# A change to a kernel

A Trainium2 kernel in raw Bass. Each change is traced through the code before it is run; then its result is given, and at the end why.

## The inputs

From the reference program:

~~~python
kernel_name = 'mk_conv_attn_hybrid_d2_conv_nchw128_1d9f73'
~~~

The reference program's inputs, by name, type and shape:

~~~text
x: float32 [4, 128, 64, 64]
L0_conv_pe: float32 [4096, 128]
L0_conv_norm_g: float32 [128]
L0_conv_norm_b: float32 [128]
L0_conv_conv1_w: float32 [128, 1, 3, 3]
L0_conv_conv1_b: float32 [128]
L0_conv_ca1_w: float32 [32, 128]
L0_conv_ca2_w: float32 [128, 32]
L0_conv_conv2_w: float32 [128, 1, 3, 3]
L0_conv_conv2_b: float32 [128]
L0_conv_head_w: float32 [1, 128]
L0_conv_head_b: float32 [1]
L0_conv_in_proj_w: float32 [512, 128]
L0_conv_conv1d_w: float32 [256, 4]
L0_conv_conv1d_b: float32 [256]
L0_conv_x_proj_w: float32 [40, 256]
L0_conv_dt_proj_w: float32 [256, 8]
L0_conv_dt_proj_b: float32 [256]
L0_conv_A_log: float32 [256, 16]
L0_conv_D: float32 [256]
L0_conv_out_proj_w: float32 [128, 256]
L1_attn_W_qkv: float32 [128, 384]
L1_attn_W_out: float32 [128, 128]
L1_attn_b_out: float32 [128]
L1_ffn_router_w: float32 [128, 8]
L1_ffn_router_b: float32 [8]
L1_ffn_expert_w: float32 [8, 128, 128]
L1_ffn_expert_b: float32 [8, 128]
~~~

## The kernel

This version passes the check below. Parts that the changes do not touch are left out, as marked.

~~~python
import numpy as np
import concourse.bass as bass
from concourse import mybir
from contextlib import ExitStack
F32, BF16, F16, I32 = mybir.dt.float32, mybir.dt.bfloat16, mybir.dt.float16, mybir.dt.int32
ALU, ACT, AX = mybir.AluOpType, mybir.ActivationFunctionType, mybir.AxisListType
B, C, H, W = 4, 128, 64, 64
L = H * W
PS = 4
NP_ = (H // PS) * (W // PS)
TT = NP_ // 128
OFF = PS * PS
NT = TT * OFF
DI, DS, DR, DC = 2 * C, 16, C // 16, 4
HD = DI // 128
CH = 512
# ... lines 17 to 23 left out
ARENA = 44032
class Chain:
    def __init__(self, eng, sem):
        self.eng, self.sem, self.n = eng, sem, 0
# ... lines 28 to 31 left out
class Kernel:
    def __init__(self, nc, ctx, ins, out, batches=B):
        self.nc, self.ctx, self.ins, self.out, self.batches = nc, ctx, ins, out, batches
        self.sems = {}
        self.sem("stored")
        def sb(name, shape, dt=F32):
            return ctx.enter_context(nc.sbuf_tensor(name, shape, dt))
        self.ident = sb("ident", [128, 128])
        self.group = sb("group", [128, 32, 4])
        self.wz = sb("wz", [128, DI])
        self.wx = sb("wx", [128, DI])
        self.taps = sb("taps", [128, HD, DC])
        self.xpw = sb("xpw", [128, HD, 128])
        self.dtw = sb("dtw", [128, DI])
        self.sel = sb("sel", [128, 32, 128], BF16)
        self.pick = sb("pick", [128, 2, HEADS, 128], F16)
        self.outw = sb("outw", [128, HD, C])
        self.wqkv = sb("wqkv", [128, 3 * C])
        self.wout = sb("wout", [128, C])
        self.expw = sb("expw", [128, NE, C])
        self.expb = sb("expb", [128, 4, C])
        self.routw = sb("routw", [128, 32])
        self.dmat = sb("dmat", [128, HD, 128])
        self.iota = sb("iota", [128, NP_], BF16)
        self.lower = sb("lower", [128, TT, NP_], BF16)
        self.rowmask = sb("rowmask", [128, NCH, 32], BF16)
        self.hwin = sb("hwin", [128, 33])
        self.owin = sb("owin", [128, 33])
        self.ca1 = sb("ca1", [128, C // 4])
        self.ca2 = sb("ca2", [C // 4, C])
        self.ones = sb("ones", [128, 128])
        self.cols = sb("cols", [128, 64])
        self.convw = sb("convw", [128, 2, 9])
        self.amat = sb("amat", [128, HD, DS])
        self.rtb = sb("rtb", [128, NE])
        self.rank8 = sb("rank8", [128, NE])
        self.perm = sb("perm", [128, TT, NP_])
        self.permt = sb("permt", [128, TT, NP_])
        self.hlast = sb("hlast", [128, DS, HD, 1])
        self.small = sb("small", [128, 160])
        self.flag = sb("flag", [1, 1], I32)
        self.R = sb("arena", [128, ARENA])
        self.ps = ctx.enter_context(nc.psum_tensor("ps", [128, 8 * CH], F32))
    def sem(self, name):
        if name not in self.sems:
            self.sems[name] = self.ctx.enter_context(self.nc.semaphore(name))
        return self.sems[name]
    def clear(self, but=0):
# ... lines 80 to 89 left out
    def bank(self, n, cols=CH, at=0):
        return self.ps[:, n * CH + at:n * CH + at + cols]
    def at(self, off, n):
        return self.R[:, off:off + n]
C_B1, C_B2, C_G, C_NB, C_HB, C_CB, C_DTB, C_D, C_ONE, C_BO = 0, 1, 2, 3, 4, 5, 7, 9, 11, 12
# ... lines 95 to 100 left out
    at = (t * PS + y) * n
    return tiles[:, at:at + n].rearrange("p (x h w) -> p x h w", x=PS, w=W // PS)
def setup(k):
    nc, w = k.nc, k.ins
    loaded, zeroed, built = k.sem("weights_loaded"), k.sem("zeroed"), k.sem("masks_built")
    pieces = []
    def col(name, at):
        return (k.cols[:, at:at + 1], w[name].rearrange("(p a) -> p a", a=1))
    pieces += [col("L0_conv_conv1_b", C_B1), col("L0_conv_conv2_b", C_B2), col("L0_conv_norm_g", C_G), col("L0_conv_norm_b", C_NB), col("L1_attn_b_out", C_BO)]
    for n, at in (("L0_conv_conv1d_b", C_CB), ("L0_conv_dt_proj_b", C_DTB), ("L0_conv_D", C_D)):
        for h in range(HD):
            pieces.append((k.cols[:, at + h:at + h + 1], w[n][h * 128:(h + 1) * 128].rearrange("(p a) -> p a", a=1)))
    pieces.append((k.cols[:, C_HB:C_HB + 1], w["L0_conv_head_b"].partition_broadcast(128)))
    pieces.append((k.convw[:, 0, :], w["L0_conv_conv1_w"].rearrange("c a y x -> c (a y x)")))
    pieces.append((k.convw[:, 1, :], w["L0_conv_conv2_w"].rearrange("c a y x -> c (a y x)")))
    pieces.append((k.wx[:, :], w["in_projT"][:, 0:DI]))
    pieces.append((k.wz[:, :], w["in_projT"][:, DI:2 * DI]))
    pieces.append((k.taps[:, :, :], w["L0_conv_conv1d_w"].rearrange("(h p) k -> p h k", h=HD)))
    pieces.append((k.outw[:, :, :], w["out_projT"].rearrange("(h p) c -> p h c", h=HD)))
    pieces.append((k.wqkv[:, :], w["L1_attn_W_qkv"]))
    pieces.append((k.wout[:, :], w["L1_attn_W_out"]))
    pieces.append((k.rtb[:, :], w["L1_ffn_router_b"].partition_broadcast(128)))
    pieces.append((k.expw[:, :, :], w["L1_ffn_expert_w"].rearrange("e d c -> d e c")))
    pieces.append((k.ca1[:, :], w["ca1T"]))
    pieces.append((k.ca2[:, :], w["ca2T"]))
    pieces.append((k.amat[:, :, :], w["L0_conv_A_log"].rearrange("(h p) s -> p h s", h=HD)))
    late = [(k.hwin[:, 1:2], w["L0_conv_head_w"].rearrange("a c -> c a"))]
    for g in range(3):
        for h in range(HD):
            late.append((k.xpw[:, h, 32 * g:32 * g + 32], w["x_projT"][h * 128:(h + 1) * 128, DR:DR + 2 * DS]))
    for h in range(HD):
        late.append((k.xpw[:, h, 96:96 + DR], w["x_projT"][h * 128:(h + 1) * 128, 0:DR]))
    late.append((k.dtw[96:96 + DR, :], w["dt_projT"]))
# ... lines 134 to 136 left out
    total = 16 * (len(pieces) + len(late))
    with nc.Block() as block:
        @block.sync
        def _(sp):
            sp.sem_inc(k.sem("stored"), 32)
            for dst, src in pieces:
# ... lines 143 to 148 left out
        def _(pool):
            step = Chain(pool, built)
            step(pool.memset(k.ident[:, :], 0.0))
            step(pool.affine_select(out=k.ident[:, :], in_=k.ident[:, :], compare_op=ALU.not_equal, fill=1.0,
# ... lines 153 to 158 left out
            step(pool.memset(k.sel[:, :, :], 0.0))
            for g in range(3):
                v = k.sel[32 * g:32 * g + 32, :, :]
# ... lines 162 to 180 left out
            step(pool.memset(k.cols[:, C_ONE:C_ONE + 1], 1.0))
        @block.vector
        def _(dve):
            for t in (k.hwin[:, :], k.xpw[:, :, :], k.dtw[:, :], k.expb[:, :, :], k.small[:, :], k.routw[:, :]):
                dve.memset(t, 0.0).then_inc(zeroed, 1)
        @block.scalar
        def _(act):
            step = Chain(act, k.sem("a_made"))
            act.wait_ge(loaded, total)
            step(act.activation(k.amat[:, :, :], k.amat[:, :, :], ACT.Exp))
            step(act.mul(k.amat[:, :, :], k.amat[:, :, :], -1.0))
            act.wait_ge(built, 2)
            for h in range(HD):
                step(act.mul(k.dmat[:, h, :], k.ident[:, :], k.cols[:, C_D + h:C_D + h + 1]))
    k.clear(but=1)
X_AT, PAD1_AT, PAD2_AT, FEAT_AT, SQ_AT, XT_AT, PE_AT, X1_AT, XP_AT, DIAG_AT = 39936, 4096, 8704, 13312, 17408, 21504, 25600, 29696, 33800, 37896
def score_and_sort(k, b):
# ... lines 198 to 203 left out
    S = k.small
# ... lines 205 to 233 left out
    with nc.Block() as block:
# ... lines 235 to 244 left out
        def _(pool):
# ... lines 246 to 249 left out
            for t in range(TT):
                for y in range(PS):
                    pool.tensor_scalar(patch_tiles(xp, t, y), patch_order(x, t, y), gm, rstd, ALU.subtract, ALU.mult)\
                        .then_inc(k.sem("patches_ready"), 1)
        @block.vector
        def _(dve):
            step = Chain(dve, vch)
            for n in range(2):
                for t in range(PT):
                    dve.tensor_scalar(diag[:, n, t, :], k.ident[:, :], k.convw[:, n, t:t + 1], None, ALU.mult).then_inc(diag_s, 1)
# ... lines 260 to 263 left out
            dve.scalar_tensor_tensor(g2[:, 1:2], mv[:, 0:1], mv[:, 0:1], mv[:, 1:2], ALU.mult, ALU.add).then_inc(gn_in, 1)
            dve.wait_ge(gn_sum, 1)
            step(dve.tensor_copy(gm, k.bank(0, 1)))
            step(dve.tensor_tensor(t0, gm, gm, ALU.mult))
# ... lines 268 to 271 left out
            step(dve.tensor_tensor(t1, rstd, rstd, ALU.mult))
            step(dve.tensor_tensor(t1, t1, t0, ALU.mult))
            step(dve.tensor_scalar(t1, t1, -0.5, 1.5, ALU.mult, ALU.add))
            step(dve.tensor_tensor(rstd, rstd, t1, ALU.mult))
            dve.wait_ge(border, 4)
            dve.tensor_scalar(inner[0], x.rearrange("p (h w) -> p h w", w=W), gm, rstd, ALU.subtract, ALU.mult).then_inc(xn, 1)
            def taps(i, g):
                dve.wait_ge(conv, NG * i + g + 1)
                for j in range(PT, 9):
                    if j > PT:
                        dve.wait_ge(taps_s, (NG * i + g) * (9 - PT) + (j - PT))
                    ins = dve.scalar_tensor_tensor(group(feat, g), tap(i, g, j), k.convw[:, i, j:j + 1],
                                                   group(k.ps, pair(i, g)) if j == PT else group(feat, g), ALU.mult, ALU.add)
# ... lines 285 to 290 left out
            step(dve.scalar_tensor_tensor(rows[1], rows[0], -1.0 / C, rows[0], ALU.mult, ALU.mult))
# ... lines 292 to 295 left out
            dve.tensor_scalar(ctot, ctot, 1.0 / L, None, ALU.mult).then_inc(csm, 1)
# ... lines 297 to 315 left out
            step(dve.tensor_scalar(rows[3], rows[3], 0.3, None, ALU.mult))
            step(dve.scalar_tensor_tensor(rows[4], rows[2], 0.7, rows[3], ALU.mult, ALU.add))
# ... lines 318 to 320 left out
            dve.scalar_tensor_tensor(bd, rows[0][:, 0:32].unsqueeze(1).broadcast_to([128, NCH, 32]), 1.0 / OFF,
                                     k.rowmask[:, :, :], ALU.mult, ALU.mult).then_inc(bd_s, 1)
            dve.wait_ge(std, 1)
            step(dve.reciprocal(rs, rs))
            for i in range(NT):
                dve.tensor_scalar(xt[:, i * 128:(i + 1) * 128], xt[:, i * 128:(i + 1) * 128], tmv[:, i, 0:1], rs[:, i:i + 1],
                                  ALU.subtract, ALU.mult).then_inc(nrm, 1)
            dve.wait_ge(bc, 1)
            step(dve.tensor_copy(smb, k.bank(3, NP_)))
            for t in range(TT):
                step(dve.scalar_tensor_tensor(junk[:, 0:128], smb[:, 128 * t:128 * t + 128], 1.0, k.ident[:, :],
                                              ALU.mult, ALU.mult, accum_out=colv[:, t:t + 1]))
                step(dve.scalar_tensor_tensor(junk, smb, colv[:, t:t + 1], k.lower[:, t, :], ALU.is_equal, ALU.mult))
# ... lines 334 to 339 left out
        def _(act):
# ... lines 341 to 345 left out
            for g in range(NG):
                act.wait_ge(taps_s, (g + 1) * (9 - PT))
                act.activation(pad[1][:, 1 + RG * g:1 + RG * g + RG, 1:W + 1], group(feat, g), ACT.Gelu,
                               bias=k.cols[:, C_B1:C_B1 + 1], accum_out=csum[:, g:g + 1]).then_inc(gelu[0], 1)
# ... lines 350 to 352 left out
            for g in range(NG):
                act.wait_ge(taps_s, (NG + g + 1) * (9 - PT))
                act.activation(group(feat, g), group(feat, g), ACT.Gelu, scale=ca, bias=k.cols[:, C_B2:C_B2 + 1]).then_inc(gelu[1], 1)
            act.wait_ge(head, 1)
            act.wait_ge(stored, 32)
            act.activation(rows[2], k.bank(6), ACT.Sigmoid, bias=k.cols[:, C_HB:C_HB + 1]).then_inc(sigs, 1)
            act.wait_ge(pv, 1)
            act.activation(rows[3], rows[1], ACT.Sigmoid, scale=10.0 / (C - 1)).then_inc(sigs, 1)
            act.wait_ge(xtr, 1)
            act.activation(rs, rs, ACT.Sqrt).then_inc(std, 1)
            for g in range(OFF // 2):
                act.wait_ge(pmm, g + 1)
                act.activation(x1v[:, 2 * g:2 * g + 2, :], k.bank(g).rearrange("p (o s) -> p o s", o=2), ACT.Identity,
                               bias=k.cols[:, C_NB:C_NB + 1], scale=k.cols[:, C_G:C_G + 1]).then_inc(k.sem("x1_ready"), 1)
        @block.tensor
        def _(pe):
# ... lines 369 to 398 left out
            pe.matmul(k.bank(6, 1)[0:C // 4, :], k.ca1[:, :], ctot, start=True, stop=True).then_inc(hmm, 1)
            taps(1, 2)
            pe.wait_ge(hre, 1)
            pe.matmul(k.bank(7, 1), k.ca2[:, :], hid, start=True, stop=True).then_inc(amm, 1)
            taps(1, 3)
            def token_tiles(g):
                if g < 6:
                    pe.wait_ge(taps_s, (2 * NG - 3 + g // 2) * (9 - PT) + 1)
                else:
                    pe.wait_ge(k.sem("tokens_embedded"), g - 5)
                pe.wait_ge(k.sem("patches_ready"), g + 1)
                for i in range(4):
                    at = g * CH + 128 * i
                    last = pe.transpose(k.bank(token_bank[g], 128, 128 * i), xp[:, at:at + 128], k.ident[:, :])
                last.then_inc(tr, 1)
            for g in range(6):
                token_tiles(g)
            pe.wait_ge(gelu[1], NG)
            over_channels(k.bank(6), k.hwin, lambda n: feat[:, n * CH:(n + 1) * CH]).then_inc(head, 1)
            token_tiles(6)
            token_tiles(7)
            pe.wait_ge(bd_s, 1)
            pe.matmul(k.bank(3, NP_), k.ones[:, :], bd.rearrange("p n q -> p (n q)"), start=True, stop=True).then_inc(bc, 1)
            for t in range(TT):
                pe.wait_ge(pm, t + 1)
                for u in range(TT):
                    last = pe.transpose(k.bank(7, 128, NP_ * u + 128 * t), k.perm[:, t, 128 * u:128 * u + 128], k.ident[:, :])
            last.then_inc(pt, 1)
            pe.wait_ge(nrm, NT)
            for o in range(0, OFF, 2):
                if o == OFF - 2:
                    pe.wait_ge(k.sem("permt_ready"), 1)
                for oo in (o, o + 1):
                    for t in range(TT):
                        last = pe.matmul(k.bank(o // 2, NP_, (oo % 2) * NP_), xt[:, (t * OFF + oo) * 128:(t * OFF + oo + 1) * 128],
                                         k.perm[:, t, :], start=t == 0, stop=t == TT - 1)
                last.then_inc(pmm, 1)
    k.clear()
XC_AT, SZ_AT, DBC_AT, XI_AT = 0, 8192, 16384, 20480
STEPS_AT = 33792
# ... lines 439 to 446 stand in the diff
            return k.at(at[0] - cols, cols)
        self.dt, self.u = [take(HD * CH) for _ in range(2)], [take(HD * CH) for _ in range(2)]
        self.ab, self.onep, self.rx = take(HD * CH), take(HD * CH), take(HD * CH)
        self.rest = self.onep[:, 0:CH]
        self.pieces = [take(CH // 2).bitcast(BF16) for _ in range(2)]
        self.end = at[0]
        self.dbc = k.at(DBC_AT, L)
        self.xc = k.at(XC_AT, HD * L).rearrange("p (h n) -> p h n", h=HD)
        (self.dt_mm, self.ab_s, self.e_s, self.w_s, self.q_s, self.ln_s, self.rx_s, self.l1_s, self.dt_s, self.hi_s, self.mid_s,
         self.r_s, self.pc_s) = (k.sem(n) for n in (
# ... lines 457 to 477 stand in the diff
        act.wait_ge(self.e_s, c + 1)
        act.wait_ge(self.pc_s, c + 1)
        act.activation(self.onep, self.ab, ACT.Identity, bias=self.k.cols[:, C_ONE:C_ONE + 1]).then_inc(self.w_s, 1)
    def scalar_log(self, act, c):
        act.wait_ge(self.q_s, c + 1)
        act.activation(self.onep, self.onep, ACT.Ln).then_inc(self.ln_s, 1)
    def scalar_high(self, act, c, q):
        act.activation(self.pieces[q][0:96, :], self.dbc[0:96, cols_of(c)], ACT.Copy).then_inc(self.hi_s, 1)
    def scalar_middle(self, act, c, q):
        act.wait_ge(self.r_s, c + 1)
        act.activation(self.pieces[q][0:64, :], self.rest[0:64, :], ACT.Copy).then_inc(self.mid_s, 1)
    def vector_rounding(self, dve, c):
        dve.wait_ge(self.w_s, c + 1)
        dve.scalar_tensor_tensor(self.ab, self.onep, 1.0, self.ab, ALU.subtract, ALU.subtract).then_inc(self.q_s, 1)
    def pool_wait(self, pool, sem, value):
        pool.wait_ge(sem, value)
        pool.sem_inc(self.k.sem("pool_waits_met"), 1)
    def pool_remainder(self, pool, c, q):
        self.pool_wait(pool, self.hi_s, c + 1)
        pool.tensor_tensor(self.rest[0:64, :], self.dbc[0:64, cols_of(c)], self.pieces[q][0:64, :], ALU.subtract).then_inc(self.r_s, 1)
    def pool_low(self, pool, c, q):
        self.pool_wait(pool, self.mid_s, c + 1)
        pool.tensor_tensor(self.pieces[q][0:32, :], self.rest[0:32, :], self.pieces[q][0:32, :], ALU.subtract).then_inc(self.pc_s, 1)
    def pool_softplus(self, pool, c, q, part):
        if part == 0:
            self.pool_wait(pool, self.ln_s, c + 1)
            pool.tensor_tensor(self.onep, self.onep, self.ab, ALU.subtract).then_inc(self.l1_s, 1)
        if part == 1:
            self.pool_wait(pool, self.l1_s, c + 1)
            self.pool_wait(pool, self.rx_s, c * 2 + 2)
            pool.tensor_tensor(self.dt[q], self.onep, self.rx, ALU.add).then_inc(self.dt_s, 1)
        if part == 2:
# ... lines 510 to 516 stand in the diff
    sz = k.at(SZ_AT, HD * L).rearrange("p (h n) -> p h n", h=HD)
    dbc = k.at(DBC_AT, L)
    xi = k.at(XI_AT, HD * (DC - 1 + L)).rearrange("p (h n) -> p h n", h=HD)
    xi_mm, z_mm, xp_mm, xi_ev, z_ev, xp_ev, tap_s, xc_s = (k.sem(n) for n in (
        "xi_mm", "z_mm", "xproj_mm", "xi_ready", "z_ready", "dbc_ready", "taps_added", "xc_ready"))
    with nc.Block() as block:
        @block.tensor
        def _(pe):
            def xproj(c):
                pe.wait_ge(xc_s, c * HD + HD)
                pe.wait_ge(xp_ev, c + 1)
                for h in range(HD):
                    last = pe.matmul(k.bank(4), k.xpw[:, h, :], xc[:, h, cols_of(c)], start=h == 0, stop=h == HD - 1)
                last.then_inc(xp_mm, 1)
            def inproj(c):
                for h in range(HD):
                    pe.wait_ge(xi_ev, c * HD + (h + 1))
                    pe.matmul(k.bank(h), k.wx[:, h * 128:(h + 1) * 128], x1[:, cols_of(c)], start=True, stop=True).then_inc(xi_mm, 1)
                for h in range(HD):
                    pe.wait_ge(z_ev, c * HD + (h + 1))
                    pe.matmul(k.bank(2 + h), k.wz[:, h * 128:(h + 1) * 128], x1[:, cols_of(c)], start=True, stop=True).then_inc(z_mm, 1)
            inproj(0)
            for c in range(1, 4):
                inproj(c)
# ... lines 541 to 547 stand in the diff
            xproj(NCH - 1)
        @block.scalar
        def _(act):
            def keep_xi(c):
                for h in range(HD):
                    act.wait_ge(xi_mm, c * HD + (h + 1))
                    act.activation(xi[:, h, cols_of(c, CH, DC - 1)], k.bank(h), ACT.Copy).then_inc(xi_ev, 1)
            def silu_x(c):
                for h in range(HD):
                    act.wait_ge(tap_s, c * (HD * DC) + (HD * (DC - 1) + h + 1))
                    act.activation(xc[:, h, cols_of(c)], xc[:, h, cols_of(c)], ACT.Silu,
                                   bias=k.cols[:, C_CB + h:C_CB + h + 1]).then_inc(xc_s, 1)
            def silu_z(c):
                for h in range(HD):
                    act.wait_ge(z_mm, c * HD + (h + 1))
                    act.activation(sz[:, h, cols_of(c)], k.bank(2 + h), ACT.Silu).then_inc(z_ev, 1)
            def keep_dbc(c):
                act.wait_ge(xp_mm, c + 1)
                act.activation(dbc[:, cols_of(c)], k.bank(4), ACT.Copy).then_inc(xp_ev, 1)
            for s, n in ((xi_ev, HD), (z_ev, HD), (xp_ev, 1)):
                act.sem_inc(s, n)
            def body(c):
                keep_xi(c)
                silu_x(c - 1)
                silu_z(c)
                keep_dbc(c - 1)
            keep_xi(0)
            silu_z(0)
            body(1)
            act.wait_ge(xp_ev, 2)
            steps.scalar_high(act, 0, 0)
            body(2)
# ... lines 580 to 586 stand in the diff
                body(c)
            steps.scalar_log(act, 0)
            body(NCH - 2)
            body(NCH - 1)
            silu_x(NCH - 1)
            keep_dbc(NCH - 1)
        @block.vector
        def _(dve):
            def convolve(c):
                dve.wait_ge(xi_ev, c * HD + (2 * HD))
                for t in range(DC):
                    for h in range(HD):
                        src, w, out = xi[:, h, cols_of(c, CH, t)], k.taps[:, h, t:t + 1], xc[:, h, cols_of(c)]
                        if t == 0:
                            dve.tensor_scalar(out, src, w, None, ALU.mult).then_inc(tap_s, 1)
                        else:
                            dve.wait_ge(tap_s, c * (HD * DC) + (HD * (t - 1) + h + 1))
                            dve.scalar_tensor_tensor(out, src, w, out, ALU.mult, ALU.add).then_inc(tap_s, 1)
            dve.memset(xi[:, :, 0:DC - 1], 0.0).then_inc(k.sem("xi_pad"), 1)
            dve.wait_ge(k.sem("xi_pad"), 1)
            with dve.Fori(0, 5) as c:
                convolve(c)
            steps.vector_rounding(dve, 0)
            with dve.Fori(5, NCH) as c:
                convolve(c)
        @block.gpsimd
        def _(pool):
            for p in steps.pieces:
                pool.memset(p[96:128, :], 0.0).then_inc(k.sem("p_zero"), 1)
            steps.pool_remainder(pool, 0, 0)
            steps.pool_low(pool, 0, 0)
            for part in range(3):
                if part == 2:
                    steps.pool_wait(pool, xc_s, HD)
                steps.pool_softplus(pool, 0, 0, part)
    k.clear()
def cols_of(c, n=CH, at=0):
# ... lines 624 to 649 stand in the diff
        with eng.Fori(1, NCH // 2 - 1) as cc:
            for q in range(2):
                body(cc * 2 + q, q, True)
        body(NCH - 2, 0, True)
        body(NCH - 1, 1, False)
    def first(c):
        return isinstance(c, int) and c == 0
    with nc.Block() as block:
# ... lines 658 to 687 stand in the diff
        @block.scalar
        def _(act):
# ... lines 690 to 707 stand in the diff
                        steps.scalar_one_plus(act, c + 1)
                    if more and s == 10:
                        steps.scalar_log(act, c + 1)
            chunks(body, act)
        @block.gpsimd
        def _(pool):
            def wait(sem, value):
                steps.pool_wait(pool, sem, value)
            def body(c, q, more):
# ... lines 717 to 727 stand in the diff
                        steps.pool_low(pool, c + 1, 1 - q)
                    if more and s in (10, 11, 12):
                        steps.pool_softplus(pool, c + 1, 1 - q, (10, 11, 12).index(s))
# ... lines 731 to 737 stand in the diff
            def inject(c, q, s):
# ... lines 739 to 778 stand in the diff
            steps.credit_first(dve)
            chunks(body, dve)
            finish(NCH - 1)
    k.clear()
T_AT = 20480
def unsort(k, b):
    nc = k.nc
    y = k.at(SZ_AT, HD * L).rearrange("p (h n) -> p h n", h=HD)
    om, x, xp, t1 = k.at(DBC_AT, L), k.at(0, L), k.at(4096, L), k.at(T_AT, L)
    x_in, xp_s, o_mm, o_ev, t_mm = (k.sem(n) for n in ("x_in", "patches_ready", "outproj_mm", "outproj_read", "unsort_mm"))
    t_ev = k.sem("tokens_ready")
    with nc.Block() as block:
        @block.sync
        def _(sp):
            for i in range(4):
                sp.dma_start(x[:, i * 1024:(i + 1) * 1024], k.ins["x"][b, :, i * 1024:(i + 1) * 1024]).then_inc(x_in, 16)
        @block.gpsimd
        def _(pool):
            pool.wait_ge(x_in, 64)
            for t in range(TT):
                for r in range(PS):
                    pool.tensor_copy(patch_tiles(xp, t, r), patch_order(x, t, r)).then_inc(xp_s, 1)
        @block.tensor
        def _(pe):
            for i in range(NT):
                u, o = i // OFF, i % OFF
                for h in range(HD):
                    first = u * 128 * OFF + o
                    last = pe.matmul(k.ps[:, i * 128:(i + 1) * 128], y[:, h, first:first + 127 * OFF + 1:OFF], k.outw[:, h, :],
                                     start=h == 0, stop=h == HD - 1)
                if i % 4 == 3:
                    last.then_inc(o_mm, 1)
            pe.wait_ge(o_ev, NT // 4)
            for g in range(NT // 4):
                t, o4 = g // 4, g % 4
                for u in range(TT):
                    pe.matmul(k.bank(g), k.permt[:, u, t * 128:(t + 1) * 128], om[:, u * OFF * 128 + o4 * CH:u * OFF * 128 + (o4 + 1) * CH],
                              start=u == 0, stop=False)
                pe.wait_ge(xp_s, g + 1)
                for j in range(4):
                    last = pe.matmul(k.bank(g, 128, 128 * j), xp[:, g * CH + 128 * j:g * CH + 128 * j + 128], k.ident[:, :],
# ... lines 820 to 822 left out
        def _(act):
            for g in range(0, NT // 4):
                act.wait_ge(o_mm, g + 1)
                act.activation(om[:, g * CH:(g + 1) * CH], k.bank(g), ACT.Copy).then_inc(o_ev, 1)
# ... lines 827 to 839 left out
def normalize(k, dve, act, tn_at, x_at, eps):
    x, tn = k.at(x_at, L), k.at(tn_at, L)
    S = k.small
# ... lines 843 to 857 left out
    for i in range(NT):
        dve.tensor_scalar(tn[:, i * 128:(i + 1) * 128], x[:, i * 128:(i + 1) * 128], mv[:, i, 0:1], rs[:, i:i + 1],
                          ALU.subtract, ALU.mult).then_inc(tn_s, 1)
# ... lines 861 to 871 left out
def qkv(k):
# ... lines 873 to 882 left out
    S = k.small
# ... lines 884 to 889 left out
    with nc.Block() as block:
        @block.tensor
        def _(pe):
            for i in range(NT):
                pe.wait_ge(tn_s, i + 1)
                last = pe.transpose(k.ps[:, i * 128:(i + 1) * 128], tn[:, i * 128:(i + 1) * 128], k.ident[:, :])
# ... lines 896 to 920 left out
        def _(act):
# ... lines 922 to 925 left out
            for g in range(NG):
                act.wait_ge(tr, g + 1)
                act.activation(tnt[:, g * CH:(g + 1) * CH], k.bank(g), ACT.Copy).then_inc(tr_ev, 1)
            for m in (K_, Q_):
                for c in range(NCH):
                    act.wait_ge(mm, m * NCH + c + 1)
                    act.activation(full[m][:, c * CH:(c + 1) * CH], k.bank(c), ACT.Copy).then_inc(kept, 1)
# ... lines 933 to 937 left out
            for g in range(NG):
                act.wait_ge(vmm, g + 1)
                act.activation(v[:, g * CH:(g + 1) * CH], k.bank(g), ACT.Copy).then_inc(vev, 1)
            act.wait_ge(split_s, 3)
            for h in range(HEADS):
                act.wait_ge(q0_mm, h + 1)
                act.activation(qstack[:, h, 0:CH], k.bank(h), ACT.Copy).then_inc(k.sem("q0_stacked"), 1)
        @block.vector
        def _(dve):
            normalize(k, dve, None, TN_AT, T_AT, 1e-5)
            step = Chain(dve, k.sem("v_chain"))
            def split(m, a, b):
                step(dve.tensor_scalar(hi[m][:, a:b], full[m][:, a:b], sc[:, m:m + 1], None, ALU.mult))
                dve.scalar_tensor_tensor(lo[m][:, a:b], full[m][:, a:b], sc[:, m:m + 1], hi[m][:, a:b], ALU.mult, ALU.subtract)\
                    .then_inc(split_s, 1)
            for m in (K_, Q_):
# ... lines 954 to 963 left out
                step(dve.scalar_tensor_tensor(x, x, s, s, ALU.mult, ALU.mult))
                step(dve.tensor_scalar(s, s, SPLIT, None, ALU.mult))
# ... lines 966 to 971 left out
            dve.tensor_tensor(u, mx[:, 0:1], mx[:, 1:2], ALU.mult).then_inc(root_s, 1)
# ... lines 973 to 980 left out
def attend(k):
# ... lines 982 to 993 left out
    def summed(c, p):
        before, p = (0, p + NPAIR) if p < 0 else (NA, p)
        return c * NA + (before + sum(i // 2 not in direct for i in range(p + 1)))
    def tensor(pe):
# ... lines 998 to 1016 left out
        def body(c, first):
            for j in range(NJ):
                for a in range(2):
                    p = 2 * j + a
                    pe.wait_ge(exp_s, c * NPAIR + (p + (2 if p in (1, NPAIR - 1) else 1)))
                    for e in range(2):
                        h = 2 * a + e
                        last = pe.matmul(k.bank(2 * group[p] + e), ks[:, h, j * 128:(j + 1) * 128],
                                         qs[:, h, cols_of(c)], start=True, stop=True)
# ... lines 1026 to 1041 left out
    def scalar(act):
        act.sem_inc(exp_s, 3)
        k.ready_table(act, ACT.Exp, 1)
        with act.Fori(0, NCH) as c:
            for p in range(NPAIR):
# ... lines 1047 to 1049 left out
                act.activation(probs[p % 8], k.bank(2 * group[p], 2 * CH), ACT.Exp, scale=SCALE / SPLIT ** 2).then_inc(exp_s, 1)
    def vector(dve):
        dve.sem_inc(pv_s, 4)
        dve.sem_inc(acc_s, NA)
        dve.sem_inc(norm_s, 1)
        with dve.Fori(0, NCH) as c:
# ... lines 1056 to 1068 left out
            dve.tensor_tensor(ao[:, bass.ds(c * CH, CH)], k.bank(O), rl, ALU.mult).then_inc(norm_s, 1)
    return tensor, scalar, vector
def attend_guarded(k):
# ... lines 1072 to 1121 left out
    def scalar(act):
        with act.Fori(0, NCH) as c:
            for p in range(NPAIR):
                act.wait_ge(shift_s, c * NPAIR + (p + 1 + 3))
                act.activation(probs[p % 4], probs[p % 4], ACT.Exp, scale=SCALE / SPLIT ** 2).then_inc(exp_s, 1)
    def vector(dve):
        dve.sem_inc(mb_s, 1)
        dve.sem_inc(shift_s, 3)
        dve.sem_inc(pv_s, 2)
        dve.sem_inc(norm_s, 1)
        with dve.Fori(0, NCH) as c:
            for r in range(NR):
# ... lines 1134 to 1137 left out
                dve.tensor_scalar(diag, k.ident[:, :], mcol, None, ALU.mult).then_inc(diag_s, 1)
# ... lines 1139 to 1164 left out
            dve.tensor_tensor(ao[:, bass.ds(c * CH, CH)], k.bank(O), rl, ALU.mult).then_inc(norm_s, 1)
            dve.wait_ge(norm_s, c + 2)
    return tensor, scalar, vector
def attention_out(k):
# ... lines 1169 to 1171 left out
    with nc.Block() as block:
        @block.tensor
        def _(pe):
            for c in range(NCH):
                pe.matmul(k.bank(c), k.wout[:, :], ao[:, cols_of(c)], start=True, stop=True).then_inc(o_mm, 1)
            for g in range(NT // 4):
                pe.wait_ge(o_ev, g + 1)
                for i in range(4):
                    at = g * CH + 128 * i
                    last = pe.transpose(k.bank(g, 128, 128 * i), ot[:, at:at + 128], k.ident[:, :])
                last.then_inc(t_mm, 1)
        @block.scalar
        def _(act):
            for c in range(NCH):
                act.wait_ge(o_mm, c + 1)
                act.activation(ot[:, cols_of(c)], k.bank(c), ACT.Identity, bias=k.cols[:, C_BO:C_BO + 1]).then_inc(o_ev, 1)
# ... lines 1188 to 1228 left out
def ffn(k, b):
# ... lines 1230 to 1237 left out
    cols = k.at(E0 + 4096, 256)
    m1, m2, den = (cols[:, i * NT:(i + 1) * NT] for i in range(3))
# ... lines 1240 to 1247 left out
    def spread(col):
        return col.unsqueeze(2).broadcast_to([128, NT, NE])
    with nc.Block() as block:
        @block.tensor
        def _(pe):
            for i in range(NT):
                pe.wait_ge(tn_s, i + 1)
                last = pe.transpose(k.ps[:, i * 128:(i + 1) * 128], tn[:, i * 128:(i + 1) * 128], k.ident[:, :])
                if i % 4 == 3:
                    last.then_inc(tr, 1)
            for a in range(2):
                pe.wait_ge(tr_ev, 4 * a + 4)
                for q in range(4):
                    last = pe.matmul(k.bank(a)[32 * q:32 * q + 32, :], k.routw[:, :], tnt[:, cols_of(4 * a + q)],
                                     start=True, stop=True, tile_position=(0, 32 * q))
                last.then_inc(k.sem("logits_t"), 1)
            for a in range(2):
                pe.wait_ge(k.sem("logits_kept"), a + 1)
                for i in range(4):
                    last = pe.transpose(k.bank(2 + a, 128, 128 * i), lt[:, a * CH + 128 * i:a * CH + 128 * i + 128], k.ident[:, :])
            last.then_inc(lg, 1)
            def experts(i):
                for hb in range(2):
                    last = pe.matmul(k.bank(2 * pair(i) + hb), tnt[:, i * 128:(i + 1) * 128],
                                     k.expw[:, hb * 4:hb * 4 + 4, :].rearrange("p e c -> p (e c)"), start=True, stop=True)
# ... lines 1273 to 1277 left out
            for q in range(NT // 4):
                last = pe.transpose(k.bank(q // 4, 128, 128 * (q % 4)), gpad[:, 4 * q:4 * q + 4, :].rearrange("p i e -> p (i e)"), k.ident[:, :])
# ... lines 1280 to 1286 left out
            for g in range(NG):
                pe.wait_ge(ts, 2 * (4 * g + 4))
                for i in range(4):
                    at = g * CH + 128 * i
                    pe.matmul(k.bank(g, 128, 128 * i), k.expb[:, i, :], gt[:, g * 128:(g + 1) * 128], start=True, stop=False)
                    last = pe.matmul(k.bank(g, 128, 128 * i), t1[:, at:at + 128], k.ident[:, :], start=False, stop=True)
                last.then_inc(fm, 1)
        @block.scalar
        def _(act):
            normalize(k, None, act, TN_AT, T_AT, 1e-5)
            for g in range(NG):
                act.wait_ge(tr, g + 1)
                act.activation(tnt[:, g * CH:(g + 1) * CH], k.bank(g), ACT.Copy).then_inc(tr_ev, 1)
            for a in range(2):
                act.wait_ge(k.sem("logits_t"), a + 1)
                act.activation(lt[:, a * CH:(a + 1) * CH], k.bank(a), ACT.Copy).then_inc(k.sem("logits_kept"), 1)
            act.wait_ge(lc, 1)
            act.activation(small["ex"], small["tmp"], ACT.Exp).then_inc(ex_s, 1)
            act.wait_ge(gtm, 1)
            act.activation(gt, k.bank(0, 2 * CH), ACT.Copy).then_inc(gte, 1)
            for g in range(NG):
                act.wait_ge(fm, g + 1)
                act.activation(patch_order(img, g // PS, g % PS), k.bank(g).rearrange("p (x h w) -> p x h w", x=PS, w=W // PS), ACT.Copy).then_inc(fe, 1)
# ... lines 1310 to 1323 left out
        def _(dve):
# ... lines 1325 to 1332 left out
            step(dve.tensor_tensor(tmp, tmp, k.rtb[:, :].unsqueeze(1).broadcast_to([128, NT, NE]), ALU.add))
# ... lines 1334 to 1336 left out
            order = k.rank8[:, :].unsqueeze(1).broadcast_to([128, NT, NE])
            def first_max(src, top, onehot):
                step(dve.reduce_max(top, src, axis=AX.X))
                step(dve.tensor_tensor(c1, src, spread(top), ALU.is_equal))
                step(dve.tensor_tensor(c1, c1, order, ALU.mult))
# ... lines 1342 to 1344 left out
            step(dve.scalar_tensor_tensor(e2, oh1, -4.0, ex, ALU.mult, ALU.add))
# ... lines 1346 to 1349 left out
            step(dve.tensor_tensor(gate, gate, ex, ALU.mult))
            step(dve.tensor_tensor(gate, gate, spread(den), ALU.mult))
# ... lines 1352 to 1360 left out
            for i in range(NT):
# ... lines 1362 to 1364 left out
                dve.tensor_tensor(prod[i % 4], k.bank(2 * pair(i), 2 * CH).rearrange("p (e c) -> p e c", e=NE),
                                  gate[:, i, :].unsqueeze(2).broadcast_to([128, NE, C]), ALU.mult).then_inc(ml, 1)
# ... lines 1367 to 1378 left out
    k.clear(but=1)
# ... lines 1380 to 1399 left out
def kernel(**inputs):
# ... lines 1401 to 1408 left out
    ins = {n: nc.dram_tensor(n, a.shape, mybir.dt.from_np(a.dtype), kind="ExternalInput").ap() for n, a in arrays.items()}
    out = nc.dram_tensor("out", (B, C, L), F32, kind="ExternalOutput").ap()
# ... lines 1411 to 1413 left out
~~~

## The check

Each version is built for the chip and then run in the instruction-level simulator with its race detector on. The run must end, and the outputs must be finite and agree with the reference within bounds. A version can fail by a data race, a semaphore race, a deadlock, NaN or inf, wrong values, a read of memory that it has not written, or a refusal by the build. The simulator fills memory that was never written with NaN and refuses most reads of bytes that still belong to an earlier tile. The race detector takes semaphore waits and drains, with what follows from them, as order. Queue order serves between TensorE's matmuls and transposes, except in the row-tile case below; on another engine it does not order a compute instruction's write after an earlier compute instruction's read, whatever the distance. It also counts as data races, when nothing orders them, two engines on one PSUM bank and 32-partition quadrant, reads included; two matmuls from different row tiles of one tiling mode into one bank and quadrant; and two Pool instructions in which different Q7 cores both read or both write the same 16 partitions, the cores being counted from each operand's start partition. A wait on an engine's compute instruction covers its earlier compute instructions. Most reads of SBUF or PSUM bytes last written under another tensor's name are refused, padding included.

## Change 1, to the kernel above

~~~diff
--- before.py
+++ after.py
@@ -439,8 +439,8 @@
 def halves(t):
     return t.rearrange("p (h n) -> p h n", h=HD)
 class Steps:
-    def __init__(self, k, dt_bank):
-        self.k, self.dt_bank = k, dt_bank
+    def __init__(self, k, dt_banks):
+        self.k, self.dt_banks = k, dt_banks
         at = [STEPS_AT]
         def take(cols):
             at[0] += cols
@@ -457,21 +457,20 @@
              "dt_mm", "dt_abs", "dt_exp", "dt_onep", "dt_rest", "dt_ln", "dt_relu", "log1p", "dt_ready", "high_ready",
              "middle_ready", "remainder", "pieces_ready"))
     def credit_first(self, eng):
-        for s, n in ((self.dt_mm, 1), (self.ab_s, 2), (self.e_s, 1), (self.w_s, 1), (self.q_s, 1), (self.ln_s, 1), (self.rx_s, 2),
+        for s, n in ((self.dt_mm, HD), (self.ab_s, 2), (self.e_s, 1), (self.w_s, 1), (self.q_s, 1), (self.ln_s, 1), (self.rx_s, 2),
                      (self.l1_s, 1), (self.dt_s, 2), (self.hi_s, 1), (self.mid_s, 1), (self.r_s, 1), (self.pc_s, 1)):
             eng.sem_inc(s, n)
-    def tensor_dt(self, pe, c):
+    def tensor_dt(self, pe, c, h):
         k = self.k
-        for h in range(HD):
-            last = pe.matmul(k.bank(self.dt_bank + h), k.dtw[:, h * 128:(h + 1) * 128], self.dbc[:, cols_of(c)], start=True, stop=True)
-        last.then_inc(self.dt_mm, 1)
-    def scalar_abs_exp(self, act, c):
+        pe.matmul(k.bank(self.dt_banks[h]), k.dtw[:, h * 128:(h + 1) * 128], self.dbc[:, cols_of(c)], start=True, stop=True)\
+            .then_inc(self.dt_mm, 1)
+    def scalar_abs(self, act, c, h):
         k = self.k
-        act.wait_ge(self.dt_mm, c + 1)
-        for h in range(HD):
-            bank, bias = k.bank(self.dt_bank + h), k.cols[:, C_DTB + h:C_DTB + h + 1]
-            act.activation(halves(self.ab)[:, h, :], bank, ACT.Abs, bias=bias).then_inc(self.ab_s, 1)
-            act.activation(halves(self.rx)[:, h, :], bank, ACT.Relu, bias=bias).then_inc(self.rx_s, 1)
+        act.wait_ge(self.dt_mm, c * HD + (h + 1))
+        bank, bias = k.bank(self.dt_banks[h]), k.cols[:, C_DTB + h:C_DTB + h + 1]
+        act.activation(halves(self.ab)[:, h, :], bank, ACT.Abs, bias=bias).then_inc(self.ab_s, 1)
+        act.activation(halves(self.rx)[:, h, :], bank, ACT.Relu, bias=bias).then_inc(self.rx_s, 1)
+    def scalar_exp(self, act, c):
         act.wait_ge(self.ab_s, c * 2 + 2)
         act.activation(self.ab, self.ab, ACT.Exp, scale=-1.0).then_inc(self.e_s, 1)
     def scalar_one_plus(self, act, c):
@@ -510,7 +509,7 @@
             self.pool_wait(pool, self.dt_s, c * 2 + 1)
             pool.tensor_tensor(halves(self.u[q]), halves(self.dt[q]), self.xc[:, :, cols_of(c)], ALU.mult).then_inc(self.dt_s, 1)
 def project(k):
-    steps = Steps(k, 5)
+    steps = Steps(k, (5, 6))
     nc = k.nc
     x1 = k.at(X1_AT, L)
     xc = k.at(XC_AT, HD * L).rearrange("p (h n) -> p h n", h=HD)
@@ -541,7 +540,8 @@
                 xproj(c - 1)
                 if c == 2:
                     pe.wait_ge(xp_ev, 2)
-                    steps.tensor_dt(pe, 0)
+                    for h in range(HD):
+                        steps.tensor_dt(pe, 0, h)
             with pe.Fori(4, NCH) as c:
                 inproj(c)
                 xproj(c - 1)
@@ -580,7 +580,9 @@
             steps.scalar_middle(act, 0, 0)
             body(3)
             k.ready_table(act, ACT.Exp, 1)
-            steps.scalar_abs_exp(act, 0)
+            for h in range(HD):
+                steps.scalar_abs(act, 0, h)
+            steps.scalar_exp(act, 0)
             steps.scalar_one_plus(act, 0)
             k.ready_table(act, ACT.Silu, 2)
             with act.Fori(4, NCH - 2) as c:
@@ -624,26 +626,19 @@
     return slice(c * n + at, (c + 1) * n + at) if isinstance(c, int) else bass.ds(c * n + at, n)
 def scan(k):
     nc = k.nc
-    steps = Steps(k, 0)
+    B_BANK, C_BANK, DA_BANK, Y_BANK = 0, 1, 2, 6
+    steps = Steps(k, (C_BANK, C_BANK))
     xc = steps.xc
     sz = k.at(SZ_AT, HD * L).rearrange("p (h n) -> p h n", h=HD)
     low = [k.at(a, HD * CH) for a in range(DBC_AT + L, STEPS_AT, HD * CH)]
-    da, dbx, hb, g = low[0:4], low[4:6], low[6:10], low[10:13] + [k.at(steps.end, HD * CH)]
-    cs = [k.at(steps.end + HD * CH + i * CH, CH) for i in range(3)]
-    assert steps.end + HD * CH + 3 * CH <= ARENA
+    dbx, hb, g = low[0:2], low[2:6], low[6:10]
+    cs = [low[10 + i // 2][:, (i % 2) * CH:(i % 2 + 1) * CH] for i in range(4)]
+    assert steps.end <= ARENA
     dt, u, pieces, dt_s, rx_s, pc_s = steps.dt, steps.u, steps.pieces, steps.dt_s, steps.rx_s, steps.pc_s
-    b_mm, c_mm, y_mm, da_s, dbx_s, sc_s, hl_s, hp_s, hv_s, cs_s, fin_s = (k.sem(n) for n in (
-        "b_mm", "c_mm", "y_mm", "da_ready", "dbx_ready", "scan_done", "hlast_saved", "hc_gpsimd", "hc_vector", "c_copied",
-        "chunk_done"))
-    def pooled(s):
-        return s % 4 != 3
-    NP = sum(pooled(s) for s in range(DS))
-    NV = DS - NP
-    def count(kind, c, s):
-        n = NP if kind else NV
-        if s < 0:
-            return c * n + sum(pooled(i) == kind for i in range(s + DS + 1))
-        return c * n + (n + sum(pooled(i) == kind for i in range(s + 1)))
+    b_mm, c_mm, y_mm, da_s, dbx_s, sc_s, hl_s, hc_s, cs_s, fin_s = (k.sem(n) for n in (
+        "b_mm", "c_mm", "y_mm", "da_ready", "dbx_ready", "scan_done", "hlast_saved", "hc_ready", "c_copied", "chunk_done"))
+    def da(s, h):
+        return k.bank(DA_BANK + HD * (s % 2) + h)
     def chunks(body, eng):
         for q in range(2):
             body(q, q, True)
@@ -658,30 +653,31 @@
         @block.tensor
         def _(pe):
             def total(c, s):
-                pe.wait_ge(hp_s if pooled(s) else hv_s, count(pooled(s), c, s))
+                pe.wait_ge(hc_s, c * DS + (s + 1))
                 if s == 0:
                     pe.wait_ge(fin_s, c + 1)
                     for h in range(HD):
-                        pe.matmul(k.bank(6 + h), k.dmat[:, h, :], xc[:, h, cols_of(c)], start=True, stop=False)
+                        pe.matmul(k.bank(Y_BANK + h), k.dmat[:, h, :], xc[:, h, cols_of(c)], start=True, stop=False)
                 for h in range(HD):
-                    last = pe.matmul(k.bank(6 + h), k.ident[:, :], halves(g[s % 4])[:, h, :], start=False, stop=s == DS - 1)
+                    last = pe.matmul(k.bank(Y_BANK + h), k.ident[:, :], halves(g[s % 4])[:, h, :], start=False, stop=s == DS - 1)
                 last.then_inc(y_mm, 1)
             def body(c, q, more):
                 pe.wait_ge(pc_s, c + 1)
                 for s in range(DS):
                     n = c * DS + s
                     pe.wait_ge(dbx_s, n + 1)
-                    pe.matmul(k.bank(2 + s % 2), k.sel[:, s, :], pieces[q], start=True, stop=True).then_inc(b_mm, 1)
-                    kind = pooled((s - 2) % DS)
-                    pe.wait_ge(cs_s if kind else hv_s, count(kind, c, s - 2))
-                    pe.matmul(k.bank(4 + s % 2), k.sel[:, DS + s, :], pieces[q], start=True, stop=True).then_inc(c_mm, 1)
+                    pe.matmul(k.bank(B_BANK), k.sel[:, s, :], pieces[q], start=True, stop=True).then_inc(b_mm, 1)
+                    pe.wait_ge(cs_s, n + 1)
+                    if more and 1 <= s <= HD:
+                        pe.wait_ge(rx_s, c * HD + (s + HD))
+                    pe.matmul(k.bank(C_BANK), k.sel[:, DS + s, :], pieces[q], start=True, stop=True).then_inc(c_mm, 1)
                     if s >= 4:
                         total(c, s - 4)
                     elif not first(c):
                         total(c - 1, s - 4 + DS)
-                    if more and s == 0:
-                        pe.wait_ge(rx_s, c * 2 + 2)
-                        steps.tensor_dt(pe, c + 1)
+                    if more and s < HD:
+                        pe.wait_ge(cs_s, n + 2)
+                        steps.tensor_dt(pe, c + 1, s)
             chunks(body, pe)
             for s in range(DS - 4, DS):
                 total(NCH - 1, s)
@@ -690,18 +686,19 @@
             def body(c, q, more):
                 act.wait_ge(dt_s, c * 2 + 1)
                 for s in range(DS):
-                    act.wait_ge(sc_s, c * (2 * DS) + (2 * s + 2))
+                    n = c * DS + s
                     for h in range(HD):
-                        act.activation(halves(da[s % 4])[:, h, :], halves(dt[q])[:, h, :], ACT.Exp,
-                                       scale=k.amat[:, h, s:s + 1]).then_inc(da_s, 1)
-                    if pooled(s):
-                        act.wait_ge(c_mm, c * DS + (s + 1))
-                        act.wait_ge(hp_s, count(True, c, s - 4))
-                        act.activation(cs[s % 4], k.bank(4 + s % 2), ACT.Copy).then_inc(cs_s, 1)
+                        act.wait_ge(sc_s, c * (2 * DS) + (2 * s + h + 5))
+                        act.activation(da(s, h), halves(dt[q])[:, h, :], ACT.Exp, scale=k.amat[:, h, s:s + 1]).then_inc(da_s, 1)
+                    act.wait_ge(c_mm, n + 1)
+                    act.wait_ge(hc_s, n + 1)
+                    act.activation(cs[s % 4], k.bank(C_BANK), ACT.Copy).then_inc(cs_s, 1)
                     if more and s == 0:
                         steps.scalar_high(act, c + 1, 1 - q)
+                    if more and s < HD:
+                        steps.scalar_abs(act, c + 1, s)
                     if more and s == 2:
-                        steps.scalar_abs_exp(act, c + 1)
+                        steps.scalar_exp(act, c + 1)
                     if more and s == 3:
                         steps.scalar_middle(act, c + 1, 1 - q)
                     if more and s == 7:
@@ -717,11 +714,10 @@
                 for s in range(DS):
                     wait(sc_s, c * (2 * DS) + (2 * s + 2 + 8))
                     pool.tensor_copy(k.hlast[:, s, :, :], halves(hb[s % 4])[:, :, CH - 1:CH]).then_inc(hl_s, 1)
-                    if pooled(s):
-                        wait(cs_s, count(True, c, s))
-                        wait(y_mm, c * DS + (s + 1))
-                        pool.tensor_tensor(halves(g[s % 4]), halves(hb[s % 4]), cs[s % 4].unsqueeze(1).broadcast_to([128, HD, CH]),
-                                           ALU.mult).then_inc(hp_s, 1)
+                    wait(cs_s, c * DS + (s + 2))
+                    wait(y_mm, c * DS + (s + 1))
+                    pool.tensor_tensor(halves(g[s % 4]), halves(hb[s % 4]), cs[s % 4].unsqueeze(1).broadcast_to([128, HD, CH]),
+                                       ALU.mult).then_inc(hc_s, 1)
                     if more and s == 0:
                         steps.pool_remainder(pool, c + 1, 1 - q)
                     if more and s == 5:
@@ -731,7 +727,7 @@
             pool.memset(k.hlast[:, :, :, :], 0.0).then_inc(k.sem("h_zero"), 1)
             pool.wait_ge(k.sem("h_zero"), 1)
             pool.sem_inc(hl_s, DS)
-            pool.sem_inc(hp_s, NP)
+            pool.sem_inc(hc_s, 4)
             chunks(body, pool)
         @block.vector
         def _(dve):
@@ -739,40 +735,32 @@
                 if s == 0:
                     dve.wait_ge(dt_s, c * 2 + 2)
                 dve.wait_ge(b_mm, c * DS + (s + 1))
-                dve.tensor_tensor(halves(dbx[s % 2]), halves(u[q]), k.bank(2 + s % 2).unsqueeze(1).broadcast_to([128, HD, CH]),
+                dve.tensor_tensor(halves(dbx[s % 2]), halves(u[q]), k.bank(B_BANK).unsqueeze(1).broadcast_to([128, HD, CH]),
                                   ALU.mult).then_inc(dbx_s, 1)
             def finish(c):
                 dve.wait_ge(y_mm, c * DS + (DS + 4))
-                dve.tensor_tensor(sz[:, :, cols_of(c)], k.bank(6, 2 * CH).rearrange("p (h n) -> p h n", h=HD), sz[:, :, cols_of(c)],
+                dve.tensor_tensor(sz[:, :, cols_of(c)], k.bank(Y_BANK, 2 * CH).rearrange("p (h n) -> p h n", h=HD), sz[:, :, cols_of(c)],
                                   ALU.mult).then_inc(fin_s, 1)
             def body(c, q, more):
                 inject(c, q, 0)
                 for s in range(DS):
-                    dve.wait_ge(hl_s, c * DS + (s - 3 + DS))
-                    kind = pooled((s - 4) % DS)
-                    dve.wait_ge(hp_s if kind else hv_s, count(kind, c, s - 4))
-                    dve.wait_ge(dbx_s, c * DS + (s + 1 + 2))
+                    n = c * DS + s
+                    dve.wait_ge(hl_s, n + (DS - 3))
+                    dve.wait_ge(hc_s, n + 1)
+                    dve.wait_ge(dbx_s, n + 2)
                     for h in range(HD):
                         dve.wait_ge(da_s, c * (2 * DS) + (2 * s + h + 1))
-                        dve.tensor_tensor_scan(halves(hb[s % 4])[:, h, :], halves(da[s % 4])[:, h, :], halves(dbx[s % 2])[:, h, :],
+                        dve.tensor_tensor_scan(halves(hb[s % 4])[:, h, :], da(s, h), halves(dbx[s % 2])[:, h, :],
                                                k.hlast[:, s, h, :], ALU.mult, ALU.add).then_inc(sc_s, 1)
                         if h == 0 and s < DS - 1:
-                            if s >= 1:
-                                dve.wait_ge(sc_s, c * (2 * DS) + (2 * s + 8))
+                            dve.wait_ge(sc_s, c * (2 * DS) + (2 * s + 8))
                             inject(c, q, s + 1)
-                    if not pooled(s):
-                        dve.wait_ge(c_mm, c * DS + (s + 1))
-                        dve.wait_ge(y_mm, c * DS + (s + 1))
-                        dve.wait_ge(sc_s, c * (2 * DS) + (2 * s + 2 + 8))
-                        dve.tensor_tensor(halves(g[s % 4]), halves(hb[s % 4]), k.bank(4 + s % 2).unsqueeze(1).broadcast_to([128, HD, CH]),
-                                          ALU.mult).then_inc(hv_s, 1)
                     if more and s == 8:
                         steps.vector_rounding(dve, c + 1)
                     if s == 2 and not first(c):
                         finish(c - 1)
-            dve.sem_inc(dbx_s, 2)
-            dve.sem_inc(hv_s, NV)
-            dve.sem_inc(cs_s, NP)
+            dve.sem_inc(dbx_s, 1)
+            dve.sem_inc(cs_s, 1)
             dve.sem_inc(sc_s, 8)
             dve.sem_inc(fin_s, 1)
             dve.sem_inc(y_mm, 4)
~~~

### Trace

1. Hunks in order.
 - `Steps` takes `dt_banks`. `dt_mm` gets HD=2 credits. `tensor_dt` and `scalar_abs` go per half, and `scalar_exp` is split off.
 - `project`: banks (5, 6) as before, with both halves looped on the tensor and scalar queues.
 - `scan` setup: B in bank 0, C and dt in bank 1, da in banks 2 to 5, Y in 6 and 7. dbx, hb, g and cs are re-laid in `low`. `hp_s`/`hv_s` merge into `hc_s`, and `count` is removed.
 - Tensor: `total` waits on `hc_s`. B waits on `dbx_s`, C on `cs_s` and `rx_s`, dt on `cs_s`.
 - Scalar: da goes to PSUM, and a C copy is made on every step into `cs[s % 4]`.
 - Pool: every product now runs here, with 4 credits on `hc_s`.
 - Vector: products removed, B read from bank 0, da read from PSUM, credits `dbx_s` 1 and `cs_s` 1.

2. Space. `STEPS_AT` is 33792. `take` adds 7 × 1024 + 2 × 256 = 7680, so `end` = 41472 ≤ 44032. `low` runs from 20480 to 33792 in 1024s, 13 entries. dbx takes 0–1, hb 2–5, g 6–9, and cs the halves of 10 and 11. Nothing overlaps.

3. Project. The scalar queue waits `dt_mm` ≥ h+1 for c=0, and the tensor queue raises it once per half. `scalar_exp` waits `ab_s` ≥ 2. The order is intact.

4. Bank 0. B(n) waits `dbx_s` ≥ n+1. With one credit that means dbx(n-1) has completed, so vector's read of bank 0 is over. `inject` waits `b_mm` ≥ n+1. Closed in both directions.

5. Bank 1 carries C and dt. Could dt overwrite an unread C?
 - C(n) waits `cs_s` ≥ n+1: copy n-1 done.
 - dt half s waits `cs_s` ≥ n+2: copy n done.
 - C at s=1 waits `rx_s` ≥ 2c+3 (2 credits, so half 0 of chunk c+1 relu'd), and at s=2 ≥ 2c+4 (half 1).
 - `scalar_abs(c+1, h)` waits `dt_mm` ≥ 2(c+1)+h+1, which with 2 credits is the exact matmul.
 The `rx_s` wait `c * HD + (s + HD)` closes it.

6. Banks 2–5. da(s, h) waits `sc_s` ≥ 2n+h+5. With 8 credits that is scan (n-2, h), the last reader of the same bank. Scan waits `da_s` ≥ 2n+h+1. Scalar writing step n+1 and vector reading step n use different banks. The scan's operands are PSUM da, SBUF dbx and an SBUF [P,1] start value: one PSUM tensor input, which the Trainium skill's PSUM page allows for VectorE.

7. dbx and hb. `inject(s+1)` waits `sc_s` ≥ 2n+8, so scan (n-1, 1) is done and dbx[(s+1)%2] is free. Scan waits `dbx_s` ≥ n+2, which is dbx(n). For hb[s%4], `dve.wait_ge(hc_s, n + 1)` with 4 credits means product n-4 is done, and `hl_s` ≥ n+13 with 16 credits means save n-4 is done. Both are exact.

8. cs. The copy into `cs[s % 4]` waits `hc_s` ≥ n+1, which is product n-4, its last reader. Pool waits `cs_s` ≥ n+2, which is copy n. Pool also waits `y_mm` ≥ n+1; with 4 credits that is total n-4, so overwriting g[s%4] is safe against the old reader.

9. Now the forward direction: does `total` wait for the product it reads? The line is `pe.wait_ge(hc_s, c * DS + (s + 1))`. Pool starts with `pool.sem_inc(hc_s, 4)`, so product m (m = c·DS + s) brings `hc_s` to m+5. The wait asks for m+1, which is only product m-4. For m=0 it asks 1, met by the credits alone. The removed wait used `count(pooled(s), c, s)`, which for s ≥ 0 added the n credits and so named the exact product.

10. Does another wait supply the order? First use: `total(0, 0)` at n=4 in the tensor body. Before it the queue has passed, besides `pc_s` ≥ 1 (a credit):
 - `dbx_s` ≥ 5: dbx(3), issued in vector step 2 after scan (2, 0). Vector's own waits up to there on counts that pool raises are `dt_s` ≥ 2 and `hc_s` ≥ 3, met by credits, and `hl_s` ≥ 15, met by its 16 credits.
 - `cs_s` ≥ 5: copy 3. Scalar had waited `hc_s` ≥ 4 for it, met by credits, and `sc_s` up to 12, which are vector scans.
 - `rx_s` ≥ 4 and, through scalar, `dt_mm`: scalar and tensor only.
 - `fin_s` ≥ 1: a credit.
 - `scalar_middle`, which does wait on pool's remainder (`r_s`, issued after product 0), comes after copy 3 in scalar's step 3, so copy 3 does not carry it.
 Product 0 is `pool.tensor_tensor(halves(g[s % 4]), ...)` on pool, after waits `sc_s` ≥ 10, `cs_s` ≥ 2 and `y_mm` ≥ 1. Nothing puts it before the matmul on `halves(g[0])`.

11. Middle trip, c=3, s=9: total m = 53 waits `hc_s` ≥ 54, product 49. The same body step n=57 has passed copy 56, which needed `hc_s` ≥ 57, product 52. Product 53 is still missing, one short. Last: total m = 127 waits `hc_s` ≥ 128, product 123; copy 127 is not even waited for by the tensor queue there. The gap holds at every step.

12. Would the read be of unwritten bytes instead? g[0] is at 26624, inside the `xi` range (20480 to 28678) written in `project` under the same arena name. At n=4 stale finite data or the product would be read, so the unwritten-memory check need not fire first.

13. Deadlock. `finish(c-1)` at vector step 2 waits for total(c-1, 15), issued at tensor step 3. That needs dbx(2), issued before `finish`, and for B(3) nothing further from vector; copy 2, which it also needs, waits for nothing that vector issues after `finish`. Copy n needs product n-4, which needs total n-8. No cycle appears. The wait that is too low can only release early.

14. Credits. `cs_s` ≥ 1 is met only by vector's credit, since copy 0 needs C(0) first. `hc_s` is raised by pool alone. `dt_mm` ≥ 3 takes two credits and one matmul, and half 1 needs C(1), which follows the `rx_s` wait. No ambiguous increment is seen.

15. Weighing. The layout, PSUM banks and reverse directions hold. The `total` wait ignores the four credits on `hc_s`, so TensorE reads g while pool's write of it is unordered, on every schedule as the detector counts order. Wrong values could follow, but the race should be reported first. The forecast is a data race on `g` in `scan`.

Verdict before the run: it fails with a data race (chance of passing: 4 in 100).

### Result

The version failed with a data race.

~~~text
RaceCondition: Single-core race (core 0)
READ(arena) without proper synchronization with prior op WRITE(arena) which is Pool instruction #49, but this READ is only synchronized with Pool instructions through #47.
Prior Instruction I-3325 :  PL TensorTensor out=[dt.float32@arena_set+26624:[[44032, 128], [1, 1024]]] in=[dt.float32@arena_set+22528:[[44032, 128], [1, 1024]], dt.float32@arena_set+30720:[[44032, 128], [0, 2], [1, 512]]] op=AluOpType.mult  update:S[hc_ready]++1
Current Instruction I-1467 :  PE Matmult out=[dt.float32@ps_set+3072:[[4096, 128], [1, 512]]] in=[dt.float32@arena_set+26624:[[44032, 128], [1, 512]], dt.float32@ident_set:[[128, 128], [1, 128]]] start_tensor_calc=False stop_tensor_calc=False tile_size=(128, 128) tile_position=(0, 0) 
~~~

## Trying a fix

Step 9 found this: the PE matmul I-1467 reads g[0] at arena 26624, the Pool product I-3325 (#49) writes it, and order reaches only #47, because `total` ignores the four `hc_s` credits. The repair must name product m at m+5. Step 7 also missed that `inject(c, q, 0)` lost its order after scan (c-1, 14, 1), a reader of dbx[0].

~~~diff
--- before.py
+++ after.py
@@ -654,5 +654,5 @@
         def _(pe):
             def total(c, s):
-                pe.wait_ge(hc_s, c * DS + (s + 1))
+                pe.wait_ge(hc_s, c * DS + (s + 5))
                 if s == 0:
                     pe.wait_ge(fin_s, c + 1)
@@ -743,4 +743,5 @@
                                   ALU.mult).then_inc(fin_s, 1)
             def body(c, q, more):
+                dve.wait_ge(sc_s, c * (2 * DS) + 6)
                 inject(c, q, 0)
                 for s in range(DS):
~~~

With four credits, m+5 names product m; the last total asks for 132 = 4 + 128, which is reachable. Of the totals, product n-4 needs only those through n-8, so no cycle appears. The added wait counts eight credits and all scans through step n-2, replacing the order that the removed vector product at s = 15 gave; at c = 0 credits meet it. The remaining risk is an order lost elsewhere in the merged counts or in left-out lines. Chance of passing: 86 in 100.

The patched version passed the check.

The passing run bears out the two waits together: nothing the check tests remains, though the patched version was not run on a chip. Both hunks supply missing order, and the change's layout stays whole. The second hunk was not run without the first, nor the first alone, so that the `dbx[0]` race would have been reported rests on the code.

## Why change 1 failed

The rule is the check's: semaphore waits and drains, with what follows from them, order two engines, so where nothing else gives the order the value waited for has to include the credits. Before the change `count(pooled(s), c, s)` did.

The Trainium skill's page "Trainium Architecture — The Big Picture" calls unsynchronized concurrent access to the same memory a real hazard, so TensorE could sum old bytes of g on a chip.

The trace in hindsight. Steps 9 and 10 decided it, and their counts hold.

Step 11, "Product 53 is still missing", is false. `pool_low` at s = 5 follows product 53, `scalar_one_plus` at s = 7 waits for it through `pc_s`, and C(57) waits for copy 56, issued later. Product 53 is therefore ordered, and "The gap holds at every step" falls too.

Step 15, "reverse directions hold", is false for dbx, since step 7 tested only `inject(s+1)`. On the vector queue a write is not ordered after an earlier read without a wait or an explicit drain. For c ≥ 1 the chunk's first `inject` needs one: at c = 1, `sc_s` ≥ 38. The removed product's wait with `2 * s + 2 + 8` had covered it at s = 15. The patched version puts that order back. The harm of this second race on a chip is unclear.

To carry over. When semaphores with different credits are merged, recompute for every wait which instruction its value names, forward reads included. When a block is removed, test its waits at the chunk boundary as well as inside the loop.
